# A change to a kernel

A Trainium2 kernel in raw Bass. Each change is traced through the code before it is run; then its result is given, and at the end why.

## The inputs

From the reference program:

~~~python
kernel_name = 'mk_gps_d1_gnn_r32_a7fd4b'
~~~

The reference program's inputs, by name, type and shape:

~~~text
x: float32 [10000, 512]
src: int32 [10000]
dst: int32 [10000]
L0_gnn_label: int32 [1]
L0_gnn_W1_l: float32 [512, 512]
L0_gnn_W1_r: float32 [512, 512]
L0_gnn_b1: float32 [512]
L0_gnn_W2_l: float32 [512, 512]
L0_gnn_W2_r: float32 [512, 512]
L0_gnn_b2: float32 [512]
L0_mix_w_qkv: float32 [512, 1536]
L0_mix_proj_mat: float32 [8, 64, 64]
L0_mix_w_proj: float32 [512, 512]
L0_mix_b_proj: float32 [512]
L0_ffn_Wr: float32 [512, 8]
L0_ffn_br: float32 [8]
L0_ffn_W1: float32 [8, 512, 64]
L0_ffn_b1: float32 [8, 64]
L0_ffn_W2: float32 [8, 64, 512]
L0_ffn_b2: float32 [8, 512]
~~~

## The kernel

This version passes the check below. Parts that the changes do not touch are left out, as marked.

~~~python
from contextlib import ExitStack
import concourse.bass as bass
from concourse import mybir
P = 128
D = 512
KC = D // P
TG = 4
GROUP = TG * P
N = 10000
NG = 4 * -(-N // (4 * GROUP))
NP = NG * GROUP
NT = NG * TG
PAIRS = NG // 2
TRASH = NP - P
HEADS, HD = 8, 64
EXP, EH = 8, 64
SLOTS = 21
AW = 520
# ... lines 19 to 21 left out
REG = NP + 2 * P
XT = NT + EXP
CH = 14
CW = 1120
# ... lines 26 to 30 left out
I32 = mybir.dt.int32
U32 = mybir.dt.uint32
def need(eng, sem, value):
    if not (isinstance(value, int) and value <= 0):
        eng.wait_ge(sem, value)
def active(t, lag, count):
    return not isinstance(t, int) or 0 <= t - lag < count
def turns(eng, body, tail, head=1, last=0, skip=0):
    for k in range(skip, 8 * head):
        body(k // 8, k % 8)
    with eng.Fori(head, PAIRS - last) as it:
        for k in range(8):
            body(it, k)
    for k in range(8 * last):
        body(PAIRS - last + k // 8, k % 8)
    for k in range(tail):
        body(PAIRS, k)
def group_turns(eng, body, tail, head=1, last=0):
    for b in range(2 * head):
        body(b // 2, b % 2)
    with eng.Fori(head, PAIRS - last) as it:
        for b in range(2):
            body(it, b)
    for b in range(2 * last):
        body(PAIRS - last + b // 2, b % 2)
    for b in range(tail):
        body(PAIRS + b // 2, b % 2)
def quad_turns(eng, body, tail, last=0):
    for k in range(4):
        body(0, k)
    with eng.Fori(1, NG // 4 - last) as it:
        for k in range(4):
            body(it, k)
    for k in range(4 * last):
        body(NG // 4 - last + k // 4, k % 4)
# ... lines 66 to 78 stand in the diff
          wr, br, f1, fb1, f2, fb2, ident_in, tri_in, bmask_in, hmask_in, trash_in, expand_in,
          consts_in, pad_in, out):
    with ExitStack() as ctx:
        def sb(name, shape, dt=F32):
            return ctx.enter_context(nc.sbuf_tensor(name, shape, dt))
        def sem(name):
            return ctx.enter_context(nc.semaphore(name))
        def split_d(name, shape):
            return [nc.dram_tensor(f"{name}_{n}_d", shape, F32) for n in ("high", "low")]
# ... lines 88 to 91 left out
        agg1_d = nc.dram_tensor("agg1_d", [NP, AW], F32)
# ... lines 93 to 96 left out
        xs_d = nc.dram_tensor("xs_d", [EXP * REG, AW], F32)
# ... lines 98 to 104 left out
        bank = [ctx.enter_context(nc.psum_tensor(f"bank{i}", [P, D], F32)) for i in range(8)]
        ident = sb("ident", [P, P])
# ... lines 107 to 117 left out
        def at(name, first, count=1, dt=F32, shape=None):
            return nc.alloc_sbuf_tensor_at(name, shape or [P, count, TG, D], dt,
                                           offset=base + int(first * TG * D * 4))
        def halves(name, first, count=1):
            return [at(f"{name}_high", first, count, F32R), at(f"{name}_low", first + count, count, F32R)]
        blockP, wkTs, wqTs = at("blockP", 8, shape=[P, KC, P]), at("wkTs", 10), at("wqTs", 11)
        ax, xT = at("a_x", 0, 2), halves("xnT", 2, 2)
        axr = halves("a_xn_rows", 6)
        aph = [at("a_phi_high", 8, dt=F32R, shape=[P, 2, D]), at("a_phi_low", 8.5, dt=F32R, shape=[P, 2, D])]
        G_high = at("G_high", 9, dt=F32R, shape=[P, 2, D])
        E = at("head_expand", 9.5, dt=F32R, shape=[P, KC, P])
        zs = at("z_halves", 9.75, dt=F32R, shape=[P, D])
        qbuf, rbuf = at("q_rows", 10), at("r_rows", 11)
        Wk, Wq, W1r = halves("Wk", 12), halves("Wq", 14), halves("W1r", 16)
        raw, spare = at("raw_weight", 18), halves("spare", 19)
        wps, K2T, kvT, M = at("wps", 0), at("K2T", 12), at("kvT", 13, shape=[P, KC, P]), halves("M", 14)
        wvs = at("wvs", 18)
        bagg, baT = at("b_agg", 2, shape=[P, 2, TG, AW]), halves("aggT", 5)
        rin, by, bhT = at("r_in", 7, 2), at("b_y", 10, 2), halves("hT_made", 12)
        W1l, W2l = halves("W1l", 16), spare
        zero = at("zero", 19, shape=[P, TG * AW])
        W2r = halves("W2r", 0)
        mhT, hT = [at("hT_high", 16, 2, F32R), at("hT_low", 2, 2, F32R)], at("hT", 2, 2)
# ... lines 141 to 147 stand in the diff
        rows = at("r_rows", 5, shape=[P, 4, TG, AW])
        rxn, rxT = at("r_xn", 13, shape=[P, 2, D]), at("r_xnT", 13.5, shape=[P, 2, KC, P])
        b2raw, b2s = at("b2_raw", 13, shape=[P, D]), at("b2_halves", 13.25, dt=F32R, shape=[P, D])
        def word(name, first, shape, dt=F32):
            return nc.alloc_sbuf_tensor_at(name, [P] + shape, dt, offset=base + (12 * TG * D + first) * 4)
        cst = word("moe_constants", 0, [CW])
        wrs, b1s = word("wr", 256, [KC, EXP]), word("b1_rows", 312, [EXP, EH])
        brs, rev, first = word("br", 288, [EXP]), cst[:, 296:304], cst[:, 304:312]
        order, idn = cst[:, 824:824 + XT], cst[:, 1040:1040 + NT]
        before, allp = word("r_before", 1120, [P], F32R), word("r_all", 912, [P], F32R)
# ... lines 158 to 161 left out
        run, runi = word("r_run", 1456, [EXP]), word("r_run_i", 1464, [EXP], I32)
        cn, nt = word("r_count", 1472, [EXP], I32), word("r_tiles_i", 1480, [EXP], I32)
        ntf, until, jump = (word(f"r_{n}", 1488 + 8 * i, [EXP]) for i, n in enumerate(("tiles", "until", "jump")))
        place = word("r_place_i", 1512, [4, TG, 1], I32)
        xh = word("x_relu", 1536, [2, 2, P], F32R)
# ... lines 167 to 177 stand in the diff
        dstf = sb("dstf", [P, 2, TG])
        todump = sb("todump", [P, 2, TG])
        G = sb("G", [P, 4, D])
        G_low = nc.alloc_sbuf_tensor_at("G_low", [P, 4, D], F32R, offset=nc.sbuf_base - 4 * D * 4)
# ... lines 182 to 185 left out
        eidx = sb("eidx", [P, 4, 1], I32)
        O = sb("O", [P, 4, AW])
# ... lines 188 to 193 left out
        low = sb("low", [P, 4, D])
        rd = sb("rd", [P, 2, TG])
        pd = sb("pd", [P, D])
        acc, m0 = pd, low[:, 0, :]
# ... lines 198 to 248 left out
        x_in = [sem(f"x_rows_in{k}") for k in range(8)]
        x_sc = [sem(f"x_scattered{k}") for k in range(4)]
        x_xn, x_tr, x_ev, x_lo = sem("x_xn"), sem("x_transposed"), sem("x_xnT_high"), sem("x_xnT_low")
        x_h, x_hs, x_ht = sem("x_hidden"), sem("x_hidden_bias_and_rows"), sem("x_hidden_turned")
        x_r, x_rl, x_y, x_o = sem("x_relu_high"), sem("x_relu_low"), sem("x_product"), sem("x_out")
# ... lines 254 to 257 left out
        def prepared(eng):
            eng.drain().then_inc(s_prep, 1)
            eng.wait_ge(s_prep, 5)
        def need_apart(eng, sem, value):
            need(eng, sem, value)
            if not isinstance(value, int):
                eng.sem_inc(s_past[eng.engine], 1)
        def flat(buf, b=0):
            return buf[:, b].rearrange("p c n -> p (c n)").bitcast(F32)
        def chunks(psum):
            return psum[:, :].rearrange("p (c n) -> p c n", c=KC)
        def low_half(eng, out_, full, high):
            return eng.tensor_tensor(out_, full, high.bitcast(F32), ALU.subtract)
        def kpn(w):
            return w.rearrange("(c p) n -> p c n", p=P)
        LAG = ({"gather": 2, "stats": 4, "norm": 5, "build": 5, "high": 5, "sum": 6, "scatter": 7},
# ... lines 274 to 280 stand in the diff
        def edge_steps(turn, k):
            t = 8 * turn + k
            if isinstance(t, int) and t < 32:
                return mix_edges[t]
            return [lagged(turn, k, -ahead)] if active(t, -ahead, NT + 5) else []
        def item(ph, turn, k, what):
# ... lines 287 to 290 left out
            turn_l, kk = lagged(turn, k, lag)
            return t - lag, turn_l, kk // 4, kk % 4
        def edge_load(sp, ph, turn, b):
# ... lines 294 to 296 left out
            for to, of in ((esrc[:, b, :], src_g[g]), (edst[:, b, :], dst_g[g]),
                           (erow[:, b, :], dst_row[g].to_broadcast([P, GROUP]))):
                sp.dma_start(to, of).then_inc(e_in[b], 16)
        def gather(pool, ph, i, turn, b, j, table):
            if j == 0:
                need_apart(pool, e_in[b], 48 * (ph * PAIRS + turn + 1))
            need_apart(pool, e_mm, ph * NT + i - 3)
            pool.indirect_dma_start(G[:, j, :], None, table,
                                    bass.IndirectOffsetOnAxis(ap=esrc[:, b, j:j + 1], axis=0)
                                    ).then_inc(e_g[j], 16)
        def edge_gather(pool, ph, turn, k, table, skip=0):
            it = item(ph, turn, k, "gather")
            if it and not (isinstance(it[0], int) and it[0] < skip):
                gather(pool, ph, *it, table)
        def edge_scatter(pool, ph, turn, k, agg, width):
            it = item(ph, turn, k, "scatter")
            if it:
# ... lines 314 to 318 left out
                pool.indirect_dma_start(agg, bass.IndirectOffsetOnAxis(ap=eidx[:, j, 0:1], axis=0),
                                        O[:, j, 0:width], None, compute_op=ALU.add).then_inc(e_sc, 16)
        def edge_build(dve, ph, turn, k):
            it = item(ph, turn, k, "build")
# ... lines 323 to 334 left out
            row = erow[:, b, j:GROUP:TG]
            dve.scalar_tensor_tensor(Sj[:, :], row, dstf[:, b, j:j + 1], tri[:, :], ALU.is_equal,
                                     ALU.mult, accum_out=cnt[:, j:j + 1]).then_inc(e_cnt, 1)
# ... lines 338 to 344 left out
            dve.scalar_tensor_tensor(eidx[:, j, :], cnt1[:, j:j + 1], todump[:, b, j:j + 1],
                                     dstf[:, b, j:j + 1], ALU.mult, ALU.add).then_inc(e_s, 1)
        def edge_pe(pe, ph, turn, k, psum):
            it = item(ph, turn, k, "sum")
# ... lines 349 to 355 left out
        def edge_out(act, ph, turn, k, psum):
            it = item(ph, turn, k, "sum")
            if it:
# ... lines 359 to 361 left out
                act.copy(O[:, j, 0:D], psum).then_inc(e_o, 1)
        def edge_high(act, ph, turn, k):
            it = item(ph, turn, k, "high")
            if it:
# ... lines 366 to 371 left out
                act.copy(G_high[:, j % 2, :], G[:, j, :]).then_inc(e_gh, 1)
        def edge_low(pool, ph, turn, k):
            it = item(ph, turn, k, "high")
            if it:
                i, _, _, j = it
                pool.wait_ge(e_gh, ph * NT + i + 1)
                low_half(pool, G_low[:, j, :], G[:, j, :], G_high[:, j % 2, :]).then_inc(e_gl, 1)
# ... lines 379 to 392 left out
        def _(sp):
# ... lines 394 to 396 left out
            for h in range(HEADS):
                o = HD * (h % 2)
                sp.dma_start(blockP[o:o + HD, h // 2, o:o + HD], pmat[h]).then_inc(s_wk, 16)
# ... lines 400 to 404 left out
            for o in (0, LOW):
                sp.dma_start(low[o:o + HEADS, 0, :], expand_in.rearrange("e c p -> e (c p)")).then_inc(s_w, 16)
# ... lines 407 to 415 left out
            def nodes(turn, k):
                t, b, j = 8 * turn + k, k // 4, k % 4
                g = 2 * turn + b
                if active(t, 7, NT):
                    turn7, k7 = lagged(turn, k, 7)
# ... lines 421 to 432 left out
                if active(g, 0, NG) and j == 3:
                    sp.dma_start(agg2_g[g].rearrange("p (q w) -> p q w", w=D),
                                 zs[:, None, :].bitcast(F32).to_broadcast([P, TG, D])).then_inc(s_z2, 16)
# ... lines 436 to 469 left out
            def hidden(turn, b):
                g = 2 * turn + b
                end = isinstance(g, int) and g == NG
                if active(g, 1, NG):
                    sp.wait_ge(b_hl, 4 * g)
                    sp.dma_start(hT_d[g - 1], low[:, :, :].rearrange("p c n -> p (c n)")).then_inc(b_hst, 16)
# ... lines 476 to 502 left out
            def w2_in(to, twice, odd, of):
                sp.dma_start(to[HD * twice:HD * twice + HD, odd:EXP:2, :].bitcast(F32),
                             of.ap()[HD * odd:HD * odd + HD].rearrange("h (c n) -> h c n", c=KC)).then_inc(s_f, 16)
            def mix(turn, k):
# ... lines 507 to 541 left out
                if known and g == 6 and j == 3:
                    sp.wait_ge(s_craw, 16 * 8)
                    for n in range(2):
                        sp.dma_start(W2b[HD + n:HD + n + 1, :, :].rearrange("p e n -> p (e n)").bitcast(F32),
                                     b2_d.ap()[n:n + 1]).then_inc(s_f, 16)
                        w2_in(W2b, 0, n, f2_d[1])
            turns(sp, mix, 5, head=4, last=1)
# ... lines 549 to 553 left out
            mix(PAIRS, 5)
            sp.wait_ge(m_p, NT)
            sp.dma_start(ra[1][:, :, :].rearrange("p j n -> p (j n)"), agg2_g[1]).then_inc(r_in[1], 16)
            mix(PAIRS + 1, 1)
# ... lines 558 to 560 left out
            def route(turn, k):
                g = 4 * turn + k
                if active(g, 0, NG) and not (isinstance(g, int) and g < 2):
                    need(sp, r_x2, 13 * (g - 3) - 2)
                    sp.dma_start(rp[k][:, :, :].rearrange("p j n -> p (j n)"), part_d[g]).then_inc(r_in[k], 16)
# ... lines 566 to 572 stand in the diff
                        for odd in range(2):
                            w2_in(W2a, twice, odd, f2_d[0])
            quad_turns(sp, route, 0, last=1)
            sp.wait_ge(r_tb, 1)
            for e in range(EXP):
                end = sp.value_load(runi[0:1, e:e + 1], min_val=0, max_val=EXP * REG - P)
                sp.dma_start(xs_d[bass.ds(end, P), :], pad_in).then_inc(r_pad, 16)
            for k in range(4):
                sp.wait_ge(r_sc[k], 16 * NT // 4)
# ... lines 582 to 591 stand in the diff
        @block.gpsimd
        def _(pool):
            pool.memset(zs[:, :].bitcast(F32), 0.0)
            pool.memset(E[:, :, :].bitcast(F32), 0.0)
# ... lines 596 to 604 left out
            def split(i, q):
                high, lo, full = split_parts(i, q)
                pool.wait_ge(s_hi, 4 * i + q + 1)
                low_half(pool, lo, full, high).then_inc(s_split, 1)
            def nodes(turn, k):
                t = 8 * turn + k
                slot = 2 * (k % 2)
                if active(t, 0, NT + 4):
                    need_apart(pool, a_s2, t + 1)
                    pool.tensor_scalar(veps[:, slot:slot + 2], mv[:, slot:slot + 2, 1], EPS, None, ALU.add
# ... lines 615 to 618 left out
                edge_scatter(pool, 0, turn, k, agg1_d.ap(), AW)
                if active(t, 2, NT):
                    turn2, k2 = lagged(turn, k, 2)
                    pool.wait_ge(a_xh, t - 1)
                    need(pool, a_T, t - 5)
                    low_half(pool, axr[1][:, 0, k2 % 4, :], ax[:, k2 // 4, k2 % 4, :], axr[0][:, 0, k2 % 4, :]
                             ).then_inc(a_xl, 1)
                if active(t, 4, NT):
                    rows = 128 if not (isinstance(t, int) and t - 4 >= NT - TG) else (N - (NP - GROUP)) // TG
                    pool.wait_ge(a_phi, t - 3)
                    need(pool, a_ks, t - 4)
                    pool.tensor_tensor(acc[0:rows, :], acc[0:rows, :], low[0:rows, k % 4, :], ALU.add
                                       ).then_inc(a_ks, 1)
                edge_low(pool, 0, turn, k)
                edge_gather(pool, 0, turn, k, x, skip=TG)
                if isinstance(t, int) and t in quarter:
                    split(*quarter[t])
            turns(pool, nodes, 7, head=5)
# ... lines 637 to 639 left out
            pool.wait_ge(s_z2, 16 * NG)
            def mix(turn, k):
                t = 8 * turn + k
                for te in edge_steps(turn, k):
# ... lines 644 to 650 stand in the diff
                if active(g, 3, NG):
                    k3 = (k - 3) % 4
                    need_apart(pool, r_ch, CH * (g - 2))
                    for j in range(TG):
                        pool.indirect_dma_start(xs_d.ap(), bass.IndirectOffsetOnAxis(ap=place[:, k3, j, 0:1], axis=0),
                                                rows[:, k3, j, :], None).then_inc(r_sc[k3], 16)
                if active(g, 0, NG):
                    need_apart(pool, r_x2, 13 * (g + 1))
                    pool.tensor_scalar(veps[:, :], rows[:, k, :, D + 1], EPS, None, ALU.add)
                    pool.tensor_scalar(rows[:, k, :, D + 2], rows[:, k, :, D], -1.0, None, ALU.mult).then_inc(r_v, 1)
                    pool.wait_ge(r_v, 3 * g + 1)
                    pool.tensor_tensor(rows[:, k, :, D + 1], veps[:, :], nhalf[:, :], ALU.pow).then_inc(r_v, 1)
                    pool.wait_ge(r_v, 3 * g + 2)
                    pool.tensor_tensor(rows[:, k, :, D + 2], rows[:, k, :, D + 2], rows[:, k, :, D + 1], ALU.mult
# ... lines 665 to 677 stand in the diff
                act.wait_ge(k_pe, i + 1)
                act.copy((Wk if i < KC else Wq)[0][:, 0, i % KC, :], bank[i][:, :]).then_inc(k_hi, 1)
            act.wait_ge(s_w, 16 * (len(consts) + 2))
            act.wait_ge(s_zero, 1)
            for o in (0, LOW):
                act.copy(E[o:o + HEADS, :, :].rearrange("e c p -> e (c p)"), low[o:o + HEADS, 0, :])
            prepared(act)
            def nodes(turn, k):
                t, b, j = 8 * turn + k, k // 4, k % 4
                if active(t, 4, NT):
                    act.wait_ge(a_phi, t - 3)
                    need(act, a_T, t - 5)
                    act.copy(aph[0][:, k % 2, :], low[:, k % 4, :]).then_inc(a_ph, 1)
                if active(t, 2, NT):
                    turn2, k2 = lagged(turn, k, 2)
                    act.wait_ge(a_xn, t - 1)
                    need(act, a_T, t - 5)
                    act.copy(axr[0][:, 0, k2 % 4, :], ax[:, k2 // 4, k2 % 4, :]).then_inc(a_xh, 1)
                if active(t, 6, NT):
                    turn6, k6 = lagged(turn, k, 6)
# ... lines 698 to 700 left out
                    act.activation(qr, bank[6][:, :], ACT.Relu, scale=-1.0).then_inc(a_qexp, 1)
# ... lines 702 to 705 left out
                if active(t, 3, NT):
# ... lines 707 to 710 left out
                    act.activation(lo, bank[7][:, :], ACT.Relu, scale=-1.0).then_inc(a_exp, 1)
                    act.wait_ge(a_exp, 2 * (t - 2) - 1)
                    act.activation(lo, lo, ACT.Exp, scale=-1.0).then_inc(a_exp, 1)
                if active(t, 2, NT):
                    turn2, k2 = lagged(turn, k, 2)
# ... lines 716 to 722 left out
                    act.copy(xT[0][:, b2_, :, j2 * P:(j2 + 1) * P], chunks(bank[5])).then_inc(a_ev, 1)
                if active(t, 6, NT):
# ... lines 725 to 727 left out
                    act.copy(rbuf[:, 0, k6 % 4, :], bank[4][:, :]).then_inc(a_re, 1)
                if isinstance(t, int) and t in quarter:
# ... lines 730 to 736 left out
                    act.copy(high, full).then_inc(s_hi, 1)
            turns(act, nodes, 7, head=5)
            act.wait_ge(a_T, NT)
            for i in range(KC // 2, KC):
                act.copy(K2T[:, 0, i, :], bank[i][:, :]).then_inc(c_k2, 1)
            for c in range(KC):
# ... lines 743 to 745 left out
                act.copy(M[0][:, 0, c, :], m0 if c == 0 else bank[c][:, :]).then_inc(c_mh, 1)
# ... lines 747 to 751 left out
            def y_out(turn, b, j):
                act.wait_ge(b_y, 4 * (2 * turn + b) + j + 1)
                act.copy(by[:, b, j, :], bank[4 + j % 2][:, :]).then_inc(b_yo, 1)
            def hidden(turn, b):
                g = 2 * turn + b
                if active(g, 0, NG):
                    for j in range(TG):
# ... lines 759 to 761 left out
                        act.copy(baT[0][:, 0, :, j * P:(j + 1) * P], chunks(bank[means[j]])).then_inc(b_ev, 1)
# ... lines 763 to 767 left out
                if active(g, 0, NG):
                    for o in range(KC):
# ... lines 770 to 775 left out
                        act.copy(bhT[0][:, 0, o, :], low[:, o, :]).then_inc(b_hh, 1)
            group_turns(act, hidden, 0, head=2)
            act.wait_ge(b_hl, NT)
            def mix(turn, k):
                t = 8 * turn + k
                edges = edge_steps(turn, k)
                if active(t, 1, NT) and k % 4 == 1:
# ... lines 783 to 785 left out
                    act.copy(zs[0:STACK, :], pd[0:STACK, :]).then_inc(m_zh, 1)
                for te in edges[0:1]:
                    edge_high(act, 1, *te)
                if active(t, 3, NT):
                    turn3, kk = lagged(turn, k, 3)
                    act.wait_ge(m_qz, t - 2)
                    need(act, m_p, 4 * (2 * turn3 + kk // 4 - 1))
                    act.copy(mqz[0][:, kk // 4, kk % 4, :], low[:, kk % 4, :]).then_inc(m_qh, 1)
                if active(t, 4, NT):
                    turn4, kk = lagged(turn, k, 4)
                    if kk % 4 == 0:
                        act.wait_ge(m_ht[kk // 4], 16 * (turn4 + 1))
                    act.copy(mhT[0][:, kk // 4, kk % 4, :], hT[:, kk // 4, kk % 4, :]).then_inc(m_hh, 1)
# ... lines 799 to 803 left out
                if isinstance(t, int) and t == 16:
                    act.wait_ge(s_craw, 16 * 3)
                    act.copy(b2s[LOW:STACK, :], b2raw[LOW:STACK, :]).then_inc(s_b2, 1)
                    act.copy(b2s[0:EXP, :], b2raw[0:EXP, :]).then_inc(s_b2, 1)
            act.wait_ge(b_yst[1], 16 * (PAIRS - 1))
            for j, steps in enumerate(((0, 1), (2, 3), (4,), ())):
# ... lines 810 to 816 stand in the diff
                    i = 4 * (g - 1) + j
                    if j == 0:
                        act.wait_ge(r_v, 3 * g)
# ... lines 820 to 823 left out
                def turned(j):
# ... lines 825 to 827 left out
                    act.copy(rxT[:, j % 2, :, :], chunks(bank[j % 2])).then_inc(r_ev, 1)
# ... lines 829 to 835 left out
                if active(g, 1, NG):
                    normal(2)
                    turned(1)
                    normal(3)
                    turned(2)
# ... lines 841 to 862 stand in the diff
            for i in range(2 * KC):
                dve.wait_ge(k_hi, i + 1)
                w = Wk if i < KC else Wq
                low_half(dve, w[1][:, 0, i % KC, :], bank[i][:, :], w[0][:, 0, i % KC, :]).then_inc(k_lo, 1)
            dve.wait_ge(s_w, 16 * (len(consts) + 2))
            dve.tensor_tensor(bias[:, :], bias[:, :], low[:, 1, :], ALU.add)
            prepared(dve)
            def nodes(turn, k):
# ... lines 871 to 879 left out
                if edge:
                    i, turn4, b4, j4 = edge
                    dve.wait_ge(e_g[j4], 16 * (2 * turn4 + b4 + 1))
                    dve.bn_stats(est[:, :], G[:, j4, :]).then_inc(e_st, 1)
                need(dve, a_s3, t - 1)
                if active(t, 0, NT):
                    need_apart(dve, a_s1, t + 1)
                    last = dve.bn_aggr(mv[:, slot, :], st[:, :])
                if edge:
                    need_apart(dve, e_st, t - 3)
# ... lines 890 to 892 left out
                if active(t, 4, NT):
                    dve.wait_ge(a_ph, t - 3)
                    need(dve, a_T, t - 5)
                    low_half(dve, aph[1][:, k % 2, :], low[:, k % 4, :], aph[0][:, k % 2, :]).then_inc(a_pl, 1)
                edge_build(dve, 0, turn, k)
                if active(t, 1, NT):
# ... lines 899 to 902 left out
                    dve.tensor_scalar(xr, xr, mv[:, s1, 0:1], rs[:, s1:s1 + 1],
                                      ALU.subtract, ALU.mult).then_inc(a_xn, 1)
# ... lines 905 to 911 left out
                if active(t, 6, NT):
                    qr = qbuf[:, 0, (k - 6) % 4, :]
                    dve.wait_ge(a_qexp, 2 * (t - 5))
                    dve.scalar_tensor_tensor(qr, bank[6][:, :], 0.0, qr, ALU.max, ALU.add).then_inc(a_qphi, 1)
                if active(t, 3, NT):
                    lo = low[:, (k - 3) % 4, :]
                    dve.wait_ge(a_exp, 2 * (t - 2))
                    dve.scalar_tensor_tensor(lo, bank[7][:, :], 0.0, lo, ALU.max, ALU.add).then_inc(a_phi, 1)
                if active(t, 2, NT):
                    turn2, k2 = lagged(turn, k, 2)
# ... lines 922 to 948 left out
            def mean(turn, b):
# ... lines 950 to 957 left out
                for j in range(TG):
                    dve.tensor_scalar(agg[:, j, 0:D], agg[:, j, 0:D], rd[:, b, j:j + 1], None,
                                      ALU.mult).then_inc(b_ag, 1)
            def hidden(turn, b):
# ... lines 962 to 971 left out
                def low_of(o):
                    dve.wait_ge(b_hh, 4 * g + o + 1)
                    low_half(dve, bhT[1][:, 0, o, :], low[:, o, :], bhT[0][:, 0, o, :]).then_inc(b_hl, 1)
# ... lines 975 to 986 left out
            def mix(turn, k):
                t = 8 * turn + k
                if active(t, 1, NT) and k % 4 == 1:
                    g = 2 * turn + k // 4
                    dve.wait_ge(m_zh, g + 1)
                    low_half(dve, zs[LOW:STACK, :], pd[LOW:STACK, :], zs[LOW:STACK, :]).then_inc(m_zl, 1)
                if active(t, 3, NT):
                    turn3, kk = lagged(turn, k, 3)
                    dve.wait_ge(m_zb, t - 2)
                    dve.tensor_tensor(low[:, kk % 4, :], phq[kk // 4][:, 0, kk % 4, :], bank[kk % 2][:, :],
                                      ALU.mult).then_inc(m_qz, 1)
                for te in edge_steps(turn, k):
                    edge_build(dve, 1, *te)
                if active(t, 9, NT):
                    turn9, kk = lagged(turn, k, 9)
# ... lines 1002 to 1005 left out
                    dve.tensor_tensor(xr, bank[4 + kk % 2][:, :], xr, ALU.add).then_inc(m_po, 1)
                if active(t, 4, NT):
                    turn4, kk = lagged(turn, k, 4)
                    dve.wait_ge(m_qh, t - 3)
                    low_half(dve, mqz[1][:, kk // 4, kk % 4, :], low[:, kk % 4, :],
                             mqz[0][:, kk // 4, kk % 4, :]).then_inc(m_ql, 1)
                    dve.wait_ge(m_hh, t - 3)
                    low_half(dve, mhT[1][:, kk // 4, kk % 4, :], hT[:, kk // 4, kk % 4, :],
# ... lines 1014 to 1016 left out
                    dve.wait_ge(m_den, g + 1)
                    need(dve, m_zl, g)
                    dve.reciprocal(pd[0:STACK, :], bank[2][0:STACK, :]).then_inc(m_z, 1)
# ... lines 1020 to 1026 stand in the diff
            dve.tensor_copy(before[:, :], cst[:, 0:P])
            dve.tensor_copy(allp[:, :], cst[:, P:2 * P])
            dve.tensor_copy(xh[HD:P, :, 1, :], cst[HD:P, None, P:2 * P].to_broadcast([HD, 2, P]))
            def over(small):
                return small[:, :, None].to_broadcast([P, TG, EXP])
            def each(row):
                return row[:, None, :].to_broadcast([P, TG, EXP])
            def route(turn, k):
                g, k2 = 4 * turn + k, (k - 2) % 4
                n = CH * (g - 2)
                def x2(j):
# ... lines 1038 to 1040 left out
                    row = rows[:, k, j, 0:D]
                    if j == 0:
                        dve.tensor_copy(rd[:, k % 2, :], rdeg[:, bass.ds(4 * g, TG)]).then_inc(r_x2, 1)
# ... lines 1044 to 1046 left out
                    dve.scalar_tensor_tensor(row, ra[k][:, j, :], rd[:, k % 2, j:j + 1], rp[k][:, j, :],
                                             ALU.mult, ALU.add).then_inc(r_x2, 1)
                    dve.wait_ge(r_x2, i + 1)
                    dve.bn_stats(st[:, :], row).then_inc(r_x2, 1)
                    need_apart(dve, r_x2, i + 2)
                    dve.bn_aggr(rows[:, k, j, D:D + 2], st[:, :]).then_inc(r_x2, 1)
                def best():
                    dve.wait_ge(r_l, 4 * (g - 1))
                    dve.tensor_tensor(lg[:, :, :], bank[2 + 4 * (k % 2)][:, 0:TG * EXP].rearrange(
                        "p (j e) -> p j e", j=TG), each(brs), ALU.add).then_inc(r_ch, 1)
# ... lines 1057 to 1059 left out
                    dve.tensor_tensor(td[:, :], mx[:, :], mx[:, :], ALU.subtract).then_inc(r_ch, 1)
                    dve.tensor_tensor(eq[:, :, :], lg[:, :, :], over(mx), ALU.is_equal).then_inc(r_ch, 1)
                    dve.wait_ge(r_ch, n + 4)
                    dve.tensor_tensor(sc[:, :, :], eq[:, :, :], each(rev), ALU.mult).then_inc(r_ch, 1)
# ... lines 1064 to 1067 left out
                def places():
                    dve.tensor_copy(rows[:, k2, :, D + 4], idn[:, bass.ds(4 * (g - 2), TG)])
                    dve.wait_ge(r_rk, g - 1)
                    dve.tensor_tensor(pos[:, :, :], bank[3][:, 0:TG * EXP].rearrange("p (j e) -> p j e", j=TG),
                                      each(run), ALU.add).then_inc(r_ch, 1)
# ... lines 1073 to 1075 left out
                    dve.tensor_tensor(pos[:, :, :], pos[:, :, :], onehot[:, :, :].bitcast(F32), ALU.mult
                                      ).then_inc(r_ch, 1)
                    dve.wait_ge(r_ch, n + 9)
                    dve.tensor_tensor(rows[:, k2, :, D + 3], te[:, :], rt[:, :], ALU.mult).then_inc(r_ch, 1)
                    dve.wait_ge(r_ch, n + 10)
                    dve.tensor_reduce(pf[:, :], pos[:, :, :], axis=mybir.AxisListType.X, op=ALU.add).then_inc(r_ch, 1)
                    dve.tensor_tensor(run[:, :], run[:, :], bank[3][:, 64:64 + EXP], ALU.add).then_inc(r_ch, 1)
                    dve.wait_ge(r_ch, n + 12)
                    dve.tensor_copy(place[:, k2, :, 0], pf[:, :]).then_inc(r_ch, 1)
# ... lines 1085 to 1091 left out
                x2(3)
            quad_turns(dve, route, 2)
            def made(n, ins):
                ins.then_inc(r_tb, 1)
# ... lines 1096 to 1101 stand in the diff
            made(4, dve.tensor_copy(ntf[one, :], nt[one, :]))
            made(5, dve.tensor_copy(until[one, 0:1], ntf[one, 0:1]))
            for e in range(1, EXP - 1):
                made(5 + e, dve.tensor_tensor(until[one, e:e + 1], until[one, e - 1:e], ntf[one, e:e + 1], ALU.add))
            made(12, dve.tensor_scalar(jump[one, :], ntf[one, :], -float(P), float(REG), ALU.mult, ALU.add))
            wide = [1, EXP - 1, XT]
            made(13, dve.tensor_tensor(past[one, :, :], order[one, None, :].to_broadcast(wide),
                                       until[one, 0:EXP - 1, None].to_broadcast(wide), ALU.is_ge))
            made(14, dve.tensor_tensor(gone[one, :, :], past[one, :, :],
                                       jump[one, 0:EXP - 1, None].to_broadcast(wide), ALU.mult))
            made(15, dve.tensor_reduce(tabf[one, 0, :], past[one, :, :].rearrange("p e u -> p u e"),
                                       axis=mybir.AxisListType.X, op=ALU.add))
            made(16, dve.tensor_reduce(tabf[one, 1, :], gone[one, :, :].rearrange("p e u -> p u e"),
                                       axis=mybir.AxisListType.X, op=ALU.add))
            made(17, dve.scalar_tensor_tensor(tabf[one, 1, :], order[one, :], float(P), tabf[one, 1, :],
                                              ALU.mult, ALU.add))
# ... lines 1118 to 1156 stand in the diff
            for i in range(2 * KC):
                w = wkTs if i < KC else wqTs
                for c in range(KC):
                    last = pe.matmul(bank[i][:, c * P:(c + 1) * P], w[:, 0, c, (i % KC) * P:(i % KC + 1) * P],
# ... lines 1161 to 1173 left out
            def turn_tile(psum, row):
                for c in range(KC):
                    last = pe.transpose(psum[:, c * P:(c + 1) * P], row[:, c * P:(c + 1) * P], ident[:, :])
                return last
            def nodes(turn, k):
                t = 8 * turn + k
                if active(t, 6, NT):
                    turn6, k6 = lagged(turn, k, 6)
# ... lines 1182 to 1191 left out
                if active(t, 3, NT):
                    turn3, k3 = lagged(turn, k, 3)
# ... lines 1194 to 1198 left out
                if active(t, 2, NT):
                    turn2, k2 = lagged(turn, k, 2)
# ... lines 1201 to 1203 left out
                    turn_tile(bank[5], ax[:, k2 // 4, k2 % 4, :]).then_inc(a_tr, 1)
# ... lines 1205 to 1281 left out
            def spread(turn, k):
                t = 8 * turn + k
                if active(t, 2, NT):
                    turn2, k2 = lagged(turn, k, 2)
                    if k2 % 4 == 0:
                        pe.wait_ge(m_zl, 2 * turn2 + k2 // 4 + 1)
# ... lines 1288 to 1304 left out
            def mix(turn, k):
                t, b, j = 8 * turn + k, k // 4, k % 4
                late = isinstance(t, int) and t == 8
# ... lines 1308 to 1313 left out
                if active(t, 8, NT):
                    turn8, kk = lagged(turn, k, 8)
# ... lines 1316 to 1323 left out
                    product(pp, lambda n, c: mqz[n][:, b8, c, cols], lambda n, c: M[n][:, 0, c, :],
                            start=False).then_inc(m_p, 1)
                if late:
# ... lines 1327 to 1333 stand in the diff
            def route(turn, k):
                g = 4 * turn + k
                def logits(j):
# ... lines 1337 to 1371 left out
                    logits(2)
                    logits(3)
            quad_turns(pe, route, 2)
# ... lines 1375 to 1414 stand in the diff
    import numpy as np
    import concourse.bacc as bacc
    from concourse.bass_utils import run_bass_kernel_spmd
# ... lines 1418 to 1432 left out
    consts[:, 304:312] = np.arange(EXP) * REG
    consts[:, 824:824 + XT] = np.arange(XT)
    t = np.arange(NT)
    consts[:, 1040:1040 + NT] = ((t // TG * GROUP + t % TG)[None, :] + TG * p[:, None])
    pads = np.zeros((P, AW), np.float32)
# ... lines 1438 to 1471 left out
~~~

## The check

Each version is built for the chip and then run in the instruction-level simulator with its race detector on. The run must end, and the outputs must be finite and agree with the reference within bounds. A version can fail by a data race, a semaphore race, a deadlock, NaN or inf, wrong values, a read of memory that it has not written, or a refusal by the build. The simulator fills memory that was never written with NaN and refuses most reads of bytes that still belong to an earlier tile.

## Change 1, to the kernel above

~~~diff
--- before.py
+++ after.py
@@ -66,13 +66,13 @@
     for k in range(tail):
         body(NG // 4, k)
 def tile_turns(eng, body, tail):
-    for k in range(8):
+    for k in range(16):
         body(0, k)
-    with eng.Fori(1, XT // 8) as it:
-        for k in range(8):
+    with eng.Fori(1, XT // 16) as it:
+        for k in range(16):
             body(it, k)
-    for k in range(tail):
-        body(XT // 8, k)
+    for k in range(XT % 16 + tail):
+        body(XT // 16 + k // 16, k % 16)
 def lagged(turn, k, lag, per=8):
     return turn + (k - lag) // per, (k - lag) % per
 def build(nc, x, src, dst, w1lT, w1rT, b1, w2lT, w2rT, b2, wqT, wkT, wv, pmat, wproj, bproj,
@@ -141,7 +141,7 @@
         mqz, mx_ = halves("qz", 5, 2), at("m_x", 10, 2)
         phq = [at("phi_q0", 18), at("phi_q1", 4)]
         w1s = at("W1_split", 19, dt=F32R, shape=[P, EXP, KC, 2, EH])
-        W1x = at("W1x", 0, dt=F32R, shape=[P, EXP, KC, 2, EH])
+        W1x = at("W1x", 0, dt=F32R, shape=[P, EXP * KC * P + 3 * P])
         W2a, W2b = at("W2_twice", 16, dt=F32R, shape=[P, EXP, D]), at("W2_low_b2", 19, dt=F32R, shape=[P, EXP, D])
         rp = [at(f"r_part{i}", s, shape=[P, TG, D]) for i, s in enumerate((18, 10, 11, 14))]
         ra = [at(f"r_agg{i}", s, shape=[P, TG, D]) for i, s in enumerate((4, 2, 3, 15))]
@@ -167,11 +167,11 @@
         past, gone = at("x_past", 13, shape=[P, EXP - 1, XT]), at("x_gone", 13.3125, shape=[P, EXP - 1, XT])
         tabf = at("x_table_f", 13.625, shape=[P, 2, XT])
         tabE, tabS = (at(f"x_table{i}", 13.75 + 0.0625 * i, dt=I32, shape=[P, XT]) for i in range(2))
-        xs, xo = at("x_rows", 2, shape=[P, 8, AW]), at("x_out", 10, shape=[P, 4, D])
-        xn = at("x_xn", 5, shape=[P, 2, D])
-        xT_ = [at("x_xnT_high", 5.5, dt=F32R, shape=[P, 2, KC, P]), at("x_xnT_low", 6, dt=F32R, shape=[P, 2, KC, P])]
-        xt1, xhs = at("x_t1", 7, shape=[P, 2, EH]), at("x_h", 7.125, shape=[P, 2, P])
-        xid = at("x_id", 7.5, dt=I32, shape=[P, 4, 1])
+        xs, xo = at("x_rows", 5, shape=[P, 16, AW]), at("x_out", 10, shape=[P, 4, D])
+        xn = at("x_xn", 2.25, shape=[P, 2, D])
+        xT_ = [at("x_xnT_high", 2.75, dt=F32R, shape=[P, 2, KC, P]), at("x_xnT_low", 3.25, dt=F32R, shape=[P, 2, KC, P])]
+        xt1, xhs = at("x_t1", 3.75, shape=[P, 2, EH]), at("x_h", 3.875, shape=[P, 2, P])
+        xid = at("x_id", 4, dt=I32, shape=[P, 4, 8])
         esrc = sb("esrc", [P, 2, TG], I32)
         edst = sb("edst", [P, 2, TG], I32)
         erow = sb("erow", [P, 2, GROUP], I32)
@@ -274,7 +274,7 @@
                {"gather": 0, "build": 2, "high": 2, "sum": 3, "scatter": 4})
         mix_edges, done = [], 0
         for t in range(32):
-            now = 0 if t < 6 else 1 + (t >= 8 and t % 4 == 3)
+            now = 0 if t < 6 else 1
             mix_edges.append([(s // 8, s % 8) for s in range(done, done + now)])
             done += now
         ahead = done - 32
@@ -566,7 +566,7 @@
                     sp.dma_start(ra[k][:, :, :].rearrange("p j n -> p (j n)"), agg2_g[g]).then_inc(r_in[k], 16)
                 if isinstance(g, int) and g == 3:
                     for n in range(2):
-                        sp.dma_start(W1x[:, 4 * n:4 * n + 4].rearrange("p e c n h -> p (e c n h)").bitcast(F32),
+                        sp.dma_start(W1x[:, TG * D * n:TG * D * (n + 1)].bitcast(F32),
                                      f1_d[n][:]).then_inc(s_f, 16)
                 if isinstance(g, int) and g == 16:
                     for twice in range(2):
@@ -582,10 +582,12 @@
             sp.wait_ge(r_pad, 16 * EXP)
             sp.wait_ge(r_tb, TB)
             def expert(turn, k):
-                s = 8 * turn + k
-                need(sp, x_o, s - 7)
-                row = sp.value_load(tabS[0:1, bass.ds(s, 1)], min_val=0, max_val=EXP * REG - P)
-                sp.dma_start(xs[:, k, :], xs_d[bass.ds(row, P), :]).then_inc(x_in[k], 16)
+                s = 16 * turn + k
+                if active(s, 0, XT):
+                    need(sp, x_xn, s - 7)
+                    need(sp, x_o, s - 15)
+                    row = sp.value_load(tabS[0:1, bass.ds(s, 1)], min_val=0, max_val=EXP * REG - P)
+                    sp.dma_start(xs[:, k, :], xs_d[bass.ds(row, P), :]).then_inc(x_in[k % 8], 16)
             tile_turns(sp, expert, 0)
             for k in range(4):
                 sp.wait_ge(x_sc[k], 16 * XT // 4)
@@ -644,7 +646,7 @@
                     edge_low(pool, 1, *te)
                     edge_gather(pool, 1, *te, y_d.ap())
                     edge_scatter(pool, 1, *te, agg2_d.ap(), D)
-            turns(pool, mix, 6, head=4, last=1)
+            turns(pool, mix, 11, head=4, last=1)
             pool.wait_ge(e_sc, 16 * 2 * NT)
             def route(turn, k):
                 g = 4 * turn + k
@@ -665,13 +667,13 @@
                                        ).then_inc(r_v, 1)
             quad_turns(pool, route, 3)
             def expert(turn, k):
-                s = 8 * turn + k
-                if active(s, 5, XT):
-                    i4 = (k - 5) % 4
-                    need_apart(pool, x_o, s - 4)
+                s = 16 * turn + k
+                if active(s, 9, XT):
+                    i4 = (k - 9) % 4
+                    need_apart(pool, x_o, s - 8)
                     pool.indirect_dma_start(out, bass.IndirectOffsetOnAxis(ap=xid[:, i4, 0:1], axis=0),
                                             xo[:, i4, :], None).then_inc(x_sc[i4], 16)
-            tile_turns(pool, expert, 5)
+            tile_turns(pool, expert, 9)
         @block.scalar
         def _(act):
             for i in range(2 * KC):
@@ -810,7 +812,7 @@
                 y_out(PAIRS - 1, 1, j)
                 for k in steps:
                     mix(0, k)
-            turns(act, mix, 6, head=4, last=1, skip=5)
+            turns(act, mix, 11, head=4, last=1, skip=5)
             def route(turn, k):
                 g, k1 = 4 * turn + k, (k - 1) % 4
                 def normal(j):
@@ -841,22 +843,22 @@
                     turned(3)
             quad_turns(act, route, 2)
             def expert(turn, k):
-                s, b = 8 * turn + k, k % 2
-                if active(s, 3, XT):
-                    act.wait_ge(x_ht, s - 2)
-                    need(act, x_y, s - 4)
-                    act.activation(xh[:, 1 - b, 0, :], bank[5 - b][:, 0:P], ACT.Relu)
-                    act.activation(xh[0:EH, 1 - b, 1, :], bank[5 - b][0:EH, 0:P], ACT.Relu).then_inc(x_r, 1)
+                s, b = 16 * turn + k, k % 2
+                if active(s, 2, XT):
+                    act.wait_ge(x_tr, s - 1)
+                    need(act, x_h, s - 3)
+                    act.copy(xT_[0][:, b, :, :], chunks(bank[b])).then_inc(x_ev, 1)
+                if active(s, 6, XT):
+                    act.wait_ge(x_ht, s - 5)
+                    need(act, x_y, s - 7)
+                    act.activation(xh[:, b, 0, :], bank[4 + b][:, 0:P], ACT.Relu)
+                    act.activation(xh[0:EH, b, 1, :], bank[4 + b][0:EH, 0:P], ACT.Relu).then_inc(x_r, 1)
                 if active(s, 0, XT):
-                    act.wait_ge(x_in[k], 16 * (turn + 1))
+                    act.wait_ge(x_in[k % 8], 16 * (2 * turn + k // 8 + 1))
                     need(act, x_tr, s - 1)
                     act.activation(xn[:, b, :], xs[:, k, 0:D], ACT.Identity, bias=xs[:, k, D + 2:D + 3],
                                    scale=xs[:, k, D + 1:D + 2]).then_inc(x_xn, 1)
-                if active(s, 1, XT):
-                    act.wait_ge(x_tr, s)
-                    need(act, x_h, s - 2)
-                    act.copy(xT_[0][:, 1 - b, :, :], chunks(bank[1 - b])).then_inc(x_ev, 1)
-            tile_turns(act, expert, 3)
+            tile_turns(act, expert, 6)
         @block.vector
         def _(dve):
             dve.memset(blockP[:, :, :], 0.0).then_inc(s_z, 1)
@@ -1020,7 +1022,7 @@
                 if isinstance(t, int) and t == 17:
                     dve.wait_ge(s_b2, 1)
                     low_half(dve, b2s[LOW:STACK, :], b2raw[LOW:STACK, :], b2s[LOW:STACK, :]).then_inc(s_b2, 1)
-            turns(dve, mix, 9, head=4, last=1)
+            turns(dve, mix, 11, head=4, last=1)
             dve.wait_ge(s_craw, 16 * 8)
             dve.tensor_copy(run[:, :], first)
             dve.memset(rows[:, :, :, D:AW], 0.0)
@@ -1096,6 +1098,7 @@
                 dve.wait_ge(r_tb, n)
             one = slice(0, 1)
             dve.wait_ge(r_ch, CH * NG)
+            dve.tensor_copy(W1x[:, EXP * KC * P:], cst[:, 0:3 * P])
             made(1, dve.tensor_copy(runi[one, :], run[one, :]))
             made(2, dve.scalar_tensor_tensor(cn[one, :], run[one, :], P - 1.0, first[one, :], ALU.add, ALU.subtract))
             made(3, dve.tensor_scalar(nt[one, :], cn[one, :], 7, None, ALU.arith_shift_right))
@@ -1118,39 +1121,38 @@
             made(18, dve.tensor_copy(tabE[one, :], tabf[one, 0, :]))
             made(19, dve.tensor_scalar(tabS[one, :], tabf[one, 1, :], run[one, EXP - 1:EXP], None, ALU.min))
             def expert(turn, k):
-                s, b = 8 * turn + k, k % 2
-                if active(s, 3, XT):
-                    dve.wait_ge(x_r, s - 2)
-                    low = xh[EH:P, 1 - b, 0, :]
-                    dve.scalar_tensor_tensor(low, bank[5 - b][EH:P, 0:P], 0.0, low.bitcast(F32), ALU.max,
-                                             ALU.subtract).then_inc(x_rl, 1)
-                if active(s, 2, XT):
-                    turn2, k2 = lagged(turn, k, 2)
-                    e = dve.value_load(tabE[0:1, bass.ds(8 * turn2 + k2, 1)], min_val=0, max_val=EXP - 1)
-                    dve.wait_ge(x_h, s - 1)
+                s, b = 16 * turn + k, k % 2
+                if active(s, 8, XT):
+                    turn8, k8 = lagged(turn, k, 8, 16)
+                    dve.wait_ge(x_y, s - 7)
+                    if not (isinstance(s, int) and s < 12):
+                        turn12, k12 = lagged(turn, k, 12, 16)
+                        dve.wait_ge(x_sc[k % 4], 16 * (4 * turn12 + k12 // 4 + 1))
+                    dve.scalar_tensor_tensor(xid[:, k % 4, 0:1], order[:, bass.ds(16 * turn8 + k8, 1)],
+                                             xs[:, k8, D + 5:D + 6], xs[:, k8, D + 4:D + 5], ALU.mult, ALU.add)
+                    dve.scalar_tensor_tensor(xo[:, k % 4, :], bank[6 + b][:, :], xs[:, k8, D + 3:D + 4],
+                                             xs[:, k8, 0:D], ALU.mult, ALU.add).then_inc(x_o, 1)
+                if active(s, 4, XT):
+                    turn4, k4 = lagged(turn, k, 4, 16)
+                    e = dve.value_load(tabE[0:1, bass.ds(16 * turn4 + k4, 1)], min_val=0, max_val=EXP - 1)
+                    dve.wait_ge(x_h, s - 3)
                     dve.tensor_tensor(xt1[:, b, :], bank[2 + b][:, EH:P],
                                       b1s[:, bass.ds(e, 1), :].rearrange("p a h -> p (a h)"), ALU.add
                                       ).then_inc(x_hs, 1)
-                    need(dve, x_ht, s - 3)
-                    dve.wait_ge(x_hs, 2 * (s - 2) + 1)
+                    need(dve, x_ht, s - 5)
+                    dve.wait_ge(x_hs, 2 * (s - 4) + 1)
                     dve.tensor_tensor(xhs[:, b, :].rearrange("p (a h) -> p a h", a=2),
                                       bank[2 + b][:, None, 0:EH].to_broadcast([P, 2, EH]),
                                       xt1[:, b, None, :].to_broadcast([P, 2, EH]), ALU.add).then_inc(x_hs, 1)
-                if active(s, 4, XT):
-                    turn4, k4 = lagged(turn, k, 4)
-                    dve.wait_ge(x_y, s - 3)
-                    if not (isinstance(s, int) and s < 8):
-                        turn8, k8 = lagged(turn, k, 8)
-                        dve.wait_ge(x_sc[k % 4], 16 * (2 * turn8 + k8 // 4 + 1))
-                    dve.scalar_tensor_tensor(xid[:, k % 4, :], order[:, bass.ds(8 * turn4 + k4, 1)],
-                                             xs[:, k4, D + 5:D + 6], xs[:, k4, D + 4:D + 5], ALU.mult, ALU.add)
-                    dve.scalar_tensor_tensor(xo[:, k % 4, :], bank[6 + b][:, :], xs[:, k4, D + 3:D + 4],
-                                             xs[:, k4, 0:D], ALU.mult, ALU.add).then_inc(x_o, 1)
-                if active(s, 1, XT):
-                    dve.wait_ge(x_ev, s)
-                    low_half(dve, xT_[1][:, 1 - b, :, :], chunks(bank[1 - b]), xT_[0][:, 1 - b, :, :]
-                             ).then_inc(x_lo, 1)
-            tile_turns(dve, expert, 4)
+                if active(s, 2, XT):
+                    dve.wait_ge(x_ev, s - 1)
+                    low_half(dve, xT_[1][:, b, :, :], chunks(bank[b]), xT_[0][:, b, :, :]).then_inc(x_lo, 1)
+                if active(s, 6, XT):
+                    dve.wait_ge(x_r, s - 5)
+                    low = xh[EH:P, b, 0, :]
+                    dve.scalar_tensor_tensor(low, bank[4 + b][EH:P, 0:P], 0.0, low.bitcast(F32), ALU.max,
+                                             ALU.subtract).then_inc(x_rl, 1)
+            tile_turns(dve, expert, 8)
         @block.tensor
         def _(pe):
             pe.wait_ge(s_wk, 16 * (2 + HEADS))
@@ -1327,7 +1329,7 @@
                     denominators(turn, b)
                 for te in edges[1:]:
                     edge_pe(pe, 1, *te, bank[7][:, :])
-            turns(pe, mix, 8, head=4, last=1, skip=6)
+            turns(pe, mix, 11, head=4, last=1, skip=6)
             pe.wait_ge(s_craw, 16 * 8)
             pe.wait_ge(m_qz, NT)
             pe.wait_ge(m_z, NG)
@@ -1375,40 +1377,39 @@
             pe.wait_ge(r_tb, TB)
             pe.wait_ge(s_f, 16 * 10)
             def expert(turn, k):
-                s, b = 8 * turn + k, k % 2
+                s, b = 16 * turn + k, k % 2
+                if active(s, 7, XT):
+                    turn7, k7 = lagged(turn, k, 7, 16)
+                    e = pe.value_load(tabE[0:1, bass.ds(16 * turn7 + k7, 1)], min_val=0, max_val=EXP - 1)
+                    pe.wait_ge(x_rl, s - 6)
+                    need(pe, x_o, s - 8)
+                    pe.matmul(bank[7 - b][:, :], xh[:, 1 - b, 0, :],
+                              W2a[:, bass.ds(e, 1), :].rearrange("p a n -> p (a n)"), start=True, stop=False)
+                    pe.matmul(bank[7 - b][:, :], xh[0:HD + 2, 1 - b, 1, :],
+                              W2b[0:HD + 2, bass.ds(e, 1), :].rearrange("p a n -> p (a n)"), start=False, stop=True
+                              ).then_inc(x_y, 1)
                 if active(s, 3, XT):
-                    pe.wait_ge(x_hs, 2 * (s - 2))
-                    need(pe, x_rl, s - 4)
-                    pe.transpose(bank[5 - b][:, 0:P], xhs[:, 1 - b, :], ident[:, :]).then_inc(x_ht, 1)
-                if active(s, 2, XT):
-                    turn2, k2 = lagged(turn, k, 2)
-                    e = pe.value_load(tabE[0:1, bass.ds(8 * turn2 + k2, 1)], min_val=0, max_val=EXP - 1)
-                    pe.wait_ge(x_lo, s - 1)
-                    need(pe, x_hs, 2 * (s - 3))
+                    turn3, k3 = lagged(turn, k, 3, 16)
+                    e = pe.value_load(tabE[0:1, bass.ds(16 * turn3 + k3, 1)], min_val=0, max_val=EXP - 1)
+                    pe.wait_ge(x_lo, s - 2)
+                    need(pe, x_hs, 2 * (s - 4))
                     for c in range(KC):
-                        pe.matmul(bank[2 + b][:, 0:2 * EH], xT_[0][:, b, c, :],
-                                  W1x[:, bass.ds(e, 1), c, :, :].rearrange("p a n h -> p (a n h)"),
-                                  start=c == 0, stop=False)
+                        pe.matmul(bank[3 - b][:, :], xT_[0][:, 1 - b, c, :],
+                                  W1x[:, bass.ds(e * (KC * P) + c * P, D)], start=c == 0, stop=False)
                     for c in range(KC):
-                        last = pe.matmul(bank[2 + b][:, 0:EH], xT_[1][:, b, c, :],
-                                         W1x[:, bass.ds(e, 1), c, 0, :].rearrange("p a h -> p (a h)"),
+                        last = pe.matmul(bank[3 - b][:, 0:EH], xT_[1][:, 1 - b, c, :],
+                                         W1x[:, bass.ds(e * (KC * P) + c * P, EH)],
                                          start=False, stop=c == KC - 1)
                     last.then_inc(x_h, 1)
+                if active(s, 5, XT):
+                    pe.wait_ge(x_hs, 2 * (s - 4))
+                    need(pe, x_rl, s - 6)
+                    pe.transpose(bank[5 - b][:, 0:P], xhs[:, 1 - b, :], ident[:, :]).then_inc(x_ht, 1)
                 if active(s, 1, XT):
                     pe.wait_ge(x_xn, s)
                     need(pe, x_lo, s - 2)
                     turn_tile(bank[1 - b], xn[:, 1 - b, :]).then_inc(x_tr, 1)
-                if active(s, 4, XT):
-                    turn4, k4 = lagged(turn, k, 4)
-                    e = pe.value_load(tabE[0:1, bass.ds(8 * turn4 + k4, 1)], min_val=0, max_val=EXP - 1)
-                    pe.wait_ge(x_rl, s - 3)
-                    need(pe, x_o, s - 5)
-                    pe.matmul(bank[6 + b][:, :], xh[:, b, 0, :],
-                              W2a[:, bass.ds(e, 1), :].rearrange("p a n -> p (a n)"), start=True, stop=False)
-                    pe.matmul(bank[6 + b][:, :], xh[0:HD + 2, b, 1, :],
-                              W2b[0:HD + 2, bass.ds(e, 1), :].rearrange("p a n -> p (a n)"), start=False, stop=True
-                              ).then_inc(x_y, 1)
-            tile_turns(pe, expert, 4)
+            tile_turns(pe, expert, 8)
 def kernel(x, src, dst, L0_gnn_label, L0_gnn_W1_l, L0_gnn_W1_r, L0_gnn_b1, L0_gnn_W2_l, L0_gnn_W2_r,
            L0_gnn_b2, L0_mix_w_qkv, L0_mix_proj_mat, L0_mix_w_proj, L0_mix_b_proj, L0_ffn_Wr, L0_ffn_br,
            L0_ffn_W1, L0_ffn_b1, L0_ffn_W2, L0_ffn_b2):
~~~

### Trace

1. Hunks, in order.
 - `tile_turns`: 16 tiles a turn, with remainder `XT % 16 + tail`.
 - `W1x`: flat, with 3*P extra columns.
 - `xs`, `xn`, `xT_`, `xt1`, `xhs`, `xid`: moved; `xs` has 16 slots.
 - `mix_edges`: one step per t.
 - SP `W1x` load: sliced flat.
 - SP `expert`: `x_in[k % 8]`, waits on `x_xn` and `x_o`.
 - Pool, ACT, DVE and PE mix tails: 11.
 - Pool `expert`: lag 9. ACT: lags 0, 2, 6.
 - DVE: a new `tensor_copy` into the W1x tail; expert lags 2, 4, 6, 8.
 - PE: lags 1, 3, 5, 7, and 512-column matmuls into bank 2/3.

2. Constants and trips. N=10000 gives NG=20, NP=10240, NT=80, PAIRS=10, XT=88. The head covers s=0..15, `Fori(1, 5)` covers 16..79, and the remainder starts at `body(5, 0)`, s=80. With XT % 16 = 8, tail 0 ends at s=87. Tail 6 (ACT) ends at 93, so lag 6 reaches tile 87. Tail 8 (DVE, PE) ends at 95, so lag 8 reaches 87. Tail 9 (pool) ends at `body(6, 0)`, s=96, so lag 9 reaches 87. Every `Fori` s is at least 16, above every lag. Counts close.

3. Addresses, in units of 8192 bytes.
 - W1x: 4480*4 = 17920 bytes, 0 to 2.1875.
 - xn 2.25–2.75; xT high to 3.25, low to 3.75; xt1 to 3.8125; xhs 3.875–4; xid 128 bytes from 4.
 - xs: 16*520*4 = 33280 bytes, 5 to 9.0625. xo 10–11.
 None of these overlap. Constants stay at 12, tables at 13.75, W2 at 16 and 19.

4. Older tenants. xs covers exactly `rows` (5 to 9.0625). Does SP overwrite rows still in use? It waits `r_sc[k]` at 16*80/4 = 320 for all four, and each gets 5 groups * 4 * 16 = 320. It then waits `r_tb` at TB, which follows DVE's `r_ch` at CH*NG. The normalised rows fed the logits that DVE consumed earlier. xn, xT and xhs cover `ra[1]` and `ra[2]`, and xid covers `ra[0]`; their reader is DVE's `x2`, before `r_ch` is full. ACT writes xn only after `x_in`, which follows SP's `r_tb` wait. Closed.

5. W1x tail. Columns 4096..4479 start at 2 units, inside `ra[1]`. SP writes columns 0..2047 and 2048..4095 only, so the g == 3 load stays off `ra[1]`. DVE writes the tail from `cst[:, 0:3 * P]` after `dve.wait_ge(r_ch, CH * NG)`, when the group-17 read of `ra[1]` is long over. The source is constants, router weights, biases and offsets, waited for earlier by `s_craw` at 16*8. Its loads are left out, but `wrs`, `br`, `first` and `b1s` all lie in it and are operands of the routing and expert code. The copy has no increment of its own; is PE's read ordered? DVE's queue is strict FIFO, and many later `made` instructions on DVE precede `pe.wait_ge(r_tb, TB)`. The output is F32R from an fp32 source, a legal SBUF copy.

6. PE's wide read. Expert 7, chunk 3 starts at 7*512 + 384 = 3968 and ends at 4480, the exact end. Old strides were e*512, c*128, n*64, so the first 128 columns are still high and low. The output is 512 fp32, one bank, which the Trainium skill's PSUM page gives as the limit. The extra columns hold other chunks' or experts' weights or constants, are finite, and DVE reads only 0:EH and EH:P. The low product adds into columns 0:64 in the same group with `start=False`, so nothing is cleared.

7. Parity. Lags 2, 4, 6 and 8 use b; 1, 3, 5 and 7 use 1-b. PE tile s-3 goes to `bank[3 - b]`, and DVE reads it one iteration later as `bank[2 + b]` with the flipped b. The same holds for 5-b against 4+b and 7-b against 6+b. Agreed.

8. Reuse waits.
 - xn: ACT needs `x_tr` s-1, tile s-2 turned.
 - xT: ACT needs `x_h` s-3, tile s-4 used; DVE's low half follows through `x_ev`.
 - Bank 2/3: PE needs `x_hs` 2*(s-4), tile s-5 added.
 - xhs: DVE needs `x_ht` s-5, tile s-6.
 - Bank 4/5: PE needs `x_rl` s-6, tile s-7; DVE's read there follows ACT by `x_r`.
 - xh: ACT needs `x_y` s-7, tile s-8.
 - Bank 6/7: PE needs `x_o` s-8, tile s-9.
 - Bank 0/1: PE needs `x_lo` s-2, tile s-3.
 - xo and xid: tile s-8 needs `x_sc[k % 4]` for tile s-12; at s=12 the wait is 16*1, at s=16 turn12=0, k12=4 gives 32. Both are right.

9. Shared `x_in[k % 8]`. Can loads of slots k and k+8 be in flight together, the hazard the Trainium skill's DMA page names for a shared semaphore? At s=8, SP needs `x_xn` 1, and ACT raised that only after waiting `x_in[0]` at 16. In general `x_xn` s-7 means tile s-8 was consumed. ACT's value 16*(2*turn + k//8 + 1) is 16*(s//8 + 1). Slot reuse needs `x_o` s-15, tile s-16 finished, which also covers DVE's last read of it. No race.

10. Deadlock. Suppose all engines finished iteration s-1. ACT at s needs tr(s-2), h(s-4), ht(s-6), y(s-8), all from PE's iteration s-1. DVE at s needs those plus ev(s-2) and r(s-6) from ACT at s. PE at s needs rl(s-7), o(s-9), lo(s-3), hs(s-5), xn(s-1), all from iteration s-1. SP needs older tiles, and pool's tile s-12 scatter lies behind it. No cycle.

11. Edge steps. Now t=6..31 gives 26 steps, `ahead` = -6, and t=32 continues at step 26. `active(t, 6, 85)` ends at t=90, and tail 11 reaches t=90. Gather of 79 is at t=85, sum step 82 at t=88, scatter step 83 at t=89. All four consumers get there, and old double steps (`edges[1:]`) are just empty. The lag inside t is the same on all four engines.

12. SP's mix keeps tail 5 plus `mix(PAIRS, 5)` and `mix(PAIRS + 1, 1)`. Its edge-load lines and the wait before the aggregate load are left out. The last group's load belongs to step 74, t=80 under a lag of 6, within t=84. DVE's `mx_` writes for group 19 use slot 1, so they need nothing from t=85 on. Pool still waits `e_sc` at 16*2*NT; whether SP does, and whether a six-step lag can block its loads, cannot be read from the printed lines. Nothing printed shows a fault.

13. Weighing. The riskiest new access is the shared `x_in` pair, closed by `need(sp, x_xn, s - 7)`; next is the W1x tail over `ra[1]`, closed by the `r_ch` wait and `r_tb`. The residual doubt is the six-step edge lag against SP's unseen lines. The forecast is a pass.

Verdict before the run: it passes the check (chance of passing: 82 in 100).

### Result

The version read memory that it had not written, or went out of bounds.

~~~text
RuntimeError: Attempt to read data for sbuf tensor moe_constants_116 (id: 84) accessed memory that's potentially conflicting with
  - wr_117 (line 152, 
~~~

## Why change 1 failed

Another version passed the same check. Against the failing version:

~~~diff
--- before.py
+++ after.py
@@ -584,8 +584,7 @@
             def expert(turn, k):
                 s = 16 * turn + k
                 if active(s, 0, XT):
-                    need(sp, x_xn, s - 7)
-                    need(sp, x_o, s - 15)
+                    need(sp, x_xn, s - 5)
                     row = sp.value_load(tabS[0:1, bass.ds(s, 1)], min_val=0, max_val=EXP * REG - P)
                     sp.dma_start(xs[:, k, :], xs_d[bass.ds(row, P), :]).then_inc(x_in[k % 8], 16)
             tile_turns(sp, expert, 0)
@@ -1098,7 +1097,8 @@
                 dve.wait_ge(r_tb, n)
             one = slice(0, 1)
             dve.wait_ge(r_ch, CH * NG)
-            dve.tensor_copy(W1x[:, EXP * KC * P:], cst[:, 0:3 * P])
+            dve.tensor_copy(W1x[:, EXP * KC * P:].rearrange("p (a n) -> p a n", a=3),
+                            cst[:, None, 0:P].to_broadcast([P, 3, P]))
             made(1, dve.tensor_copy(runi[one, :], run[one, :]))
             made(2, dve.scalar_tensor_tensor(cn[one, :], run[one, :], P - 1.0, first[one, :], ALU.add, ALU.subtract))
             made(3, dve.tensor_scalar(nt[one, :], cn[one, :], 7, None, ALU.arith_shift_right))
~~~

The failing line is `dve.tensor_copy(W1x[:, EXP * KC * P:], cst[:, 0:3 * P])`. It reads words 0 to 383 under the name `moe_constants`.

`word` places other tensors in that range: `wrs` ("wr") at 256 to 287, `br` at 288 to 295, and `b1s` from 312 for 8*64 = 512 words, to 823. So the read crosses bytes that belong to `wr`, and later `br` and `b1_rows`. The message names exactly this pair, `moe_constants` read against `wr`. The message shows the rule at work: most reads under one tensor's name are refused where the bytes belong to another, and this read is one of them.

Hunk 2 reads only `cst[:, None, 0:P]`, broadcast three times. Those are words 0 to 127, below `wr`, and the passing code already reads them in `dve.tensor_copy(before[:, :], cst[:, 0:P])`. Hunk 1 changes only SP's waits before the row loads, so hunk 2, which removes the foreign read, is the cure.

A chip would likely not be harmed (not run). It has no tensor names, and these words only fill padding. The padding reaches columns 128 to 511 of bank 2 or 3, and the expert code reads only `0:EH` and `EH:P`. A matmul column depends only on its own moving column, by `lhsT.T @ rhs` in the Trainium skill's page on TensorE.

The trace in hindsight. Step 5 went wrong. It quoted the source `cst[:, 0:3 * P]`, and even noted that `wrs`, `br`, `first` and `b1s` "all lie in it". For `b1s` even that is loose, since it runs to word 823 and the read ends at 383. The step then took their being loaded and used elsewhere as enough to allow the read, and step 6 added that they are finite. It never asked under which name the words are owned.

The printed lines answer that. `wrs, b1s = word("wr", 256, ...), word("b1_rows", 312, ...)` and `word("br", 288, [EXP])` are separate tensors laid over `cst`, while `rev`, `first`, `order` and `idn` are slices of `cst` itself. The end of the new read, 3*128 = 384, passes 256, the first word of `wr`. The stated check, which refuses most reads of bytes that still belong to an earlier tile, then gives the result.

Step 13 repeated the error: it called the tail copy closed by the `r_ch` wait and `r_tb`. Those order the destination and PE's later read, and say nothing about who owns the source.

To carry over. When a change adds a wide read through a tensor that has others laid over it at fixed offsets, list every tensor whose words fall inside the new range and check that the read's own name owns them all, even if the values are only padding.
